# A change to a kernel

A Trainium2 kernel in Tile for eight cores. Each change is traced through the code before it is run; then its result is given, and at the end why.

## The inputs

From the reference program:

~~~python
kernel_name = 'mk_adj_resnorm_d2_adj_r2_f175dc'
_drawn_inputs = setup_float32
def setup_float32(seed: int=0):
    np.random.seed(seed)
    _w = jnp.asarray
    def _rec_inputs():
        import jax
        import jax.numpy as jnp
        _gk = jax.random.key(0)
        x = 7.22e-05 + 1 * jax.random.normal(jax.random.fold_in(_gk, 1), (4096, 256), jnp.float32)
        _w = (1.0 + jnp.arange(4096, dtype=jnp.float32)) ** (-0.5)
        _w = _w / _w.mean()
        _pij = jnp.clip(0.00195312 * _w[:, None] * _w[None, :], 0.0, 1.0)
        _a = jax.random.uniform(jax.random.fold_in(_gk, 2), (4096, 4096)) < _pij
        _a = jnp.logical_or(_a, jnp.eye(4096, dtype=bool))
        _af = _a.astype(jnp.float32)
        _af = _af * jax.random.uniform(jax.random.fold_in(_gk, 3), (4096, 4096), jnp.float32, 0.05, 1)
        adj = _af
        return (x, adj)
    x, adj = _rec_inputs()
    def _L0_gnn_setup():
        import jax, jax.numpy as jnp
        import numpy as np
        N, NFEAT, NHID = (8192, 256, 256)
        def _gc_layer(x, adj, W):
            support = adj @ x
            h = jnp.concatenate([x, support], axis=1)
            return h @ W
        key = jax.random.key(0)
        k1, k2, k3, k4 = jax.random.split(key, 4)
        x = jax.random.normal(k1, (N, NFEAT), dtype=jnp.float32)
        adj = jax.random.uniform(k2, (N, N), dtype=jnp.float32)
        stdv1 = 1.0 / np.sqrt(NHID)
        W1 = jax.random.uniform(k3, (2 * NFEAT, NHID), dtype=jnp.float32, minval=-stdv1, maxval=stdv1)
        W2 = jax.random.uniform(k4, (2 * NHID, NHID), dtype=jnp.float32, minval=-stdv1, maxval=stdv1)
        return {'x': x, 'adj': adj, 'W1': W1, 'W2': W2}
    _L0_gnn_all = _L0_gnn_setup()
    _L0_gnn_in = {k: v for k, v in _L0_gnn_all.items() if k in ('W1', 'W2')}
    del _L0_gnn_all
    def _L1_gnn_setup():
        import jax, jax.numpy as jnp
        import numpy as np
        N = 4096
        D_IN = 256
        D_OUT = 256
        EDGE_P = 0.004
        def _xavier_uniform(key, fan_in, fan_out):
            bound = np.sqrt(6.0 / (fan_in + fan_out))
            return jax.random.uniform(key, (fan_in, fan_out), jnp.float32, -bound, bound)
        key = jax.random.key(0)
        kx, ks, kw, ku = jax.random.split(key, 4)
        x = jax.random.normal(kx, (N, D_IN), dtype=jnp.float32)
        S = (jax.random.uniform(ks, (N, N), dtype=jnp.float32) < EDGE_P).astype(jnp.float32)
        W = _xavier_uniform(kw, D_IN, D_OUT)
        U = _xavier_uniform(ku, D_OUT, D_OUT)
        return {'x': x, 'S': S, 'W': W, 'U': U}
    _L1_gnn_all = _L1_gnn_setup()
    _L1_gnn_in = {k: v for k, v in _L1_gnn_all.items() if k in ('W', 'U')}
    del _L1_gnn_all
    return {'x': x, 'adj': adj, 'L0_gnn_W1': _L0_gnn_in['W1'], 'L0_gnn_W2': _L0_gnn_in['W2'], 'L1_gnn_W': _L1_gnn_in['W'], 'L1_gnn_U': _L1_gnn_in['U']}
def setup_float32(seed=0):
    import zlib
    import numpy as np
    out = dict(_drawn_inputs(seed))
    spreads = {}
    factors = {}
    for name, (base, spread) in spreads.items():
        noise = np.random.default_rng([zlib.crc32(name.encode()), seed]).standard_normal(out[name].shape)
        drawn = base * np.exp(spread * noise) if base else spread * noise
        out[name] = jnp.asarray(drawn.astype(out[name].dtype))
    for name, factor in factors.items():
        out[name] = (out[name] * factor).astype(out[name].dtype)
    return out
def setup_inputs():
    return {k: jnp.asarray(v).astype(jnp.bfloat16) for k, v in setup_float32(0).items()}
~~~

## The kernel

This version passes the check below.

~~~python
import contextlib
import concourse.bass as bass
import concourse.tile as tile
from concourse import mybir
from concourse.masks import make_identity
BF = mybir.dt.bfloat16
F32 = mybir.dt.float32
ALU = mybir.AluOpType
ACTF = mybir.ActivationFunctionType
ENG = mybir.EngineType
NEG = -1.0e30
EPS = 1e-5
GROUPS = [list(range(8))]
def input_shard_spec():
    return {"adj": (("core_a", "core_b", "hbm"), None)}
def kernel(tc, ins, outs):
    nc = tc.nc
    x, adj, out = ins["x"], ins["adj"], outs[0]
    pid_sp = nc.sync.partition_id()
    pid_dve = nc.vector.partition_id()
    pid_pool = nc.gpsimd.partition_id()
    with contextlib.ExitStack() as st:
        const = st.enter_context(tc.tile_pool(name="const", bufs=1))
        big = st.enter_context(tc.tile_pool(name="big", bufs=1))
        work = st.enter_context(tc.tile_pool(name="work", bufs=2))
        small = st.enter_context(tc.tile_pool(name="small", bufs=4))
        pa = st.enter_context(tc.tile_pool(name="pa", bufs=1, space=bass.MemoryType.PSUM))
        pt = st.enter_context(tc.tile_pool(name="pt", bufs=2, space=bass.MemoryType.PSUM))
        po = st.enter_context(tc.tile_pool(name="po", bufs=2, space=bass.MemoryType.PSUM))
        ident = const.tile([128, 128], BF, name="ident")
        make_identity(nc, ident[:])
        mone = const.tile([128, 2], F32, name="mone")
        nc.vector.memset(mone[:], -1.0)
        mhalf = const.tile([128, 2], F32, name="mhalf")
        nc.vector.memset(mhalf[:], -0.5)
        A = [[big.tile([128, 2, 1024], BF, name="A%d%d" % (h, c), tag="abuf", bufs=8) for c in range(4)] for h in range(2)]
        Ad = const.tile([128, 4, 128], BF, name="Ad")
        X = [big.tile([128, 16, 256], BF, name="X%d" % h, tag="xx%d" % h) for h in range(2)]
        AT = big.tile([128, 32, 512], BF, name="AT")
        MB = [big.tile([128, 4096], BF, name="MB%d" % t, tag="mb%d" % t) for t in range(4)]
        H1p = [big.tile([128, 2, 8, 256], BF, name="H1%d" % h, tag="h1%d" % h) for h in range(2)]
        H1 = [H1p[s // 2][:, s % 2] for s in range(4)]
        X1p = [big.tile([128, 2, 8, 2, 128], BF, name="X1T%d" % h, tag="xx%d" % h) for h in range(2)]
        X1T = [X1p[c // 2][:, c % 2] for c in range(4)]
        HR = [big.tile([128, 2, 8, 256], BF, name="HR%d" % h, tag="hr%d" % h) for h in range(2)]
        xl = const.tile([128, 4, 256], BF, name="xl")
        W1 = const.tile([128, 4, 256], BF, name="W1")
        W2 = const.tile([128, 4, 256], BF, name="W2")
        Wt = const.tile([128, 2, 256], BF, name="Wt")
        Ut = const.tile([128, 2, 256], BF, name="Ut")
        UT = const.tile([128, 2, 256], BF, name="UT")
        WT = const.tile([128, 2, 256], BF, name="WT")
        V = const.tile([128, 2, 256], BF, name="V")
        Am = const.tile([128, 2, 256], BF, name="Am")
        y1 = const.tile([128, 4, 256], F32, name="y1")
        x1b = const.tile([128, 4, 256], BF, name="x1b")
        ob = const.tile([128, 4, 256], BF, name="ob")
        hl = const.tile([128, 4, 256], BF, name="hl", tag="hl")
        xlT = const.tile([128, 2, 512], BF, name="xlT")
        hlT = const.tile([128, 2, 512], BF, name="hlT")
        x1T = const.tile([128, 4, 2, 128], BF, name="x1T")
        qT = const.tile([128, 4, 2, 128], BF, name="qT")
        def load_a(h, c0, c1):
            return nc.sync.dma_start(out=A[h][c0 // 1024][:, :, c0 % 1024:(c1 - 1) % 1024 + 1],
                                     in_=adj[h * 256:(h + 1) * 256, c0:c1].rearrange("(t p) c -> p t c", p=128))
        def load_at(h, c0, c1):
            nc.sync.dma_start_transpose(out=AT[:, c0 // 128:c1 // 128, h * 256:(h + 1) * 256],
                                        in_=adj[h * 256:(h + 1) * 256, c0:c1])
        def after(inst, *others):
            for o in others:
                tc.add_manual_dep(inst.ins, o.ins.name, mybir.DependencyInfo(
                    mybir.DependencyClass.Sync, mybir.DependencyReason.DATA), reason="dma order")
        def load_x(c0, c1):
            nc.sync.dma_start(out=X[c0 // 2048][:, c0 % 2048 // 128:((c1 - 1) % 2048 + 1) // 128, :],
                              in_=x[c0:c1, :].rearrange("(k p) f -> p k f", p=128))
        def load_w(dst, name):
            return nc.sync.dma_start(out=dst[:], in_=ins[name].rearrange("(k p) f -> p k f", p=128))
        with tc.manual_schedule(engines={ENG.SP}):
            for c in range(8):
                load_a(0, c * 512, c * 512 + 512)
                if c < 7:
                    load_x(c * 512, c * 512 + 512)
            load_x(3584, 3840)
            load_x(3840, 4096)
            nc.sync.dma_start(out=xl[:], in_=x[bass.ds(pid_sp * 512, 512), :].rearrange("(t p) f -> p t f", p=128))
            load_w(W1, "L0_gnn_W1")
            load_at(1, 0, 512)
            load_at(1, 512, 1536)
            load_at(1, 1536, 2816)
            load_at(1, 2816, 4096)
            load_w(Ut, "L1_gnn_U")
            load_w(Wt, "L1_gnn_W")
            for t in range(4):
                nc.sync.dma_start(out=Ad[:, t, :], in_=adj[t * 128:(t + 1) * 128, bass.ds(pid_sp * 512 + t * 128, 128)])
        def gc_rows(t, selfT, supT, W):
            p = po.tile([128, 256], F32, name="hrow", tag="o")
            for f in range(2):
                nc.tensor.matmul(p[:], selfT[:, f, t * 128:(t + 1) * 128], W[:, f, :], start=(f == 0), stop=False)
            for f in range(2):
                nc.tensor.matmul(p[:], supT[f], W[:, 2 + f, :], start=False, stop=(f == 1))
            return p
        def transpose_rows(src, dst, t0, nt):
            tp = pt.tile([128, 2, nt, 128], BF, name="tpr", tag="tp")
            for f in range(2):
                for t in range(nt):
                    nc.tensor.transpose(tp[:, f, t, :], src[:, t0 + t, f * 128:(f + 1) * 128], ident[:])
            nc.vector.tensor_copy(out=dst[:, :, t0 * 128:(t0 + nt) * 128].rearrange("p f (t i) -> p f t i", t=nt), in_=tp[:])
        def ln_stats(src):
            mv = small.tile([128, 2], F32, name="mv")
            stats = small.tile([128, 6], F32, name="stats")
            ve = small.tile([128, 1], F32, name="ve")
            rstd = small.tile([128, 1], F32, name="rstd")
            nc.vector.bn_stats(out=stats[:], in_=src)
            nc.vector.bn_aggr(out=mv[:], in_=stats[:])
            nc.vector.tensor_scalar(out=ve[:], in0=mv[:, 1:2], scalar1=EPS, scalar2=None, op0=ALU.add)
            nc.gpsimd.tensor_tensor(out=rstd[:], in0=ve[:], in1=mhalf[:, 0:1], op=ALU.pow)
            return mv, rstd
        def ln_apply(dst, src, mv, rstd):
            nc.vector.tensor_scalar(out=dst, in0=src, scalar1=mv[:, 0:1], scalar2=rstd[:],
                                    op0=ALU.subtract, op1=ALU.mult)
        with tc.manual_schedule(engines={ENG.PE, ENG.DVE, ENG.Activation, ENG.Pool}):
            acc2 = {}
            def layer2(s, t):
                if s == 0:
                    acc2[t] = pa.tile([128, 512], F32, name="acc2_%d" % t, offset=t * 2048)
                for r in range(8):
                    for f in range(2):
                        nc.tensor.matmul(acc2[t][:, f * 128:(f + 1) * 128], H1[s][:, r, f * 128:(f + 1) * 128],
                                         AT[:, r * 4 + s, t * 128:(t + 1) * 128],
                                         start=(s == 0 and r == 0 and f == 0), stop=(s == 3 and r == 7), skip_group_check=True)
            def wtr(src, dst):
                tp = pt.tile([128, 2, 2, 128], BF, name="tpw", tag="tp")
                for a in range(2):
                    for b in range(2):
                        nc.tensor.transpose(tp[:, b, a, :], src[:, a, b * 128:(b + 1) * 128], ident[:])
                nc.scalar.copy(out=dst[:].rearrange("p b (a i) -> p b a i", a=2), in_=tp[:])
            with tc.collective(replica_groups=GROUPS, shared_outs=[h_[:] for h_ in H1p], sems=4) as cc:
                acc1 = {}
                def tr1(h, g):
                    tp = pt.tile([128, 4, 2, 128], BF, name="tpa", tag="tp")
                    for kk in range(4):
                        for t in range(2):
                            nc.tensor.transpose(tp[:, kk, t, :], A[h][g // 2][:, t, (g % 2 * 4 + kk) * 128:(g % 2 * 4 + kk + 1) * 128], ident[:])
                    dst = AT[:, g * 4:g * 4 + 4, h * 256:(h + 1) * 256]
                    src = tp[:].rearrange("p k t i -> p k (t i)")
                    if g % 2 == 0:
                        nc.vector.tensor_copy(out=dst, in_=src)
                    else:
                        nc.scalar.copy(out=dst, in_=src)
                def mm1(h, g):
                    if g == 0:
                        acc1[h] = pa.tile([128, 2, 256], F32, name="acc1_%d" % h, offset=(2 + h) * 2048)
                    for k in range(g * 4, g * 4 + 4):
                        for f in range(2):
                            nc.tensor.matmul(acc1[h][:, f, :], X[k // 16][:, k % 16, f * 128:(f + 1) * 128],
                                             AT[:, k, h * 256:(h + 1) * 256], start=(k == 0 and f == 0), stop=(k == 31),
                                             skip_group_check=True)
                def evac1(h):
                    s = work.tile([128, 2, 256], BF, name="supT", tag="supT")
                    nc.vector.tensor_copy(out=s[:, 0, :], in_=acc1[h][:, 0, :])
                    nc.scalar.copy(out=s[:, 1, :], in_=acc1[h][:, 1, :])
                    return s
                def rows1(h, s):
                    for tt in range(2):
                        t = 2 * h + tt
                        p = gc_rows(t, xlT, [s[:, f, tt * 128:(tt + 1) * 128] for f in range(2)], W1)
                        if tt == 0:
                            nc.vector.tensor_scalar(out=hl[:, t, :], in0=p[:], scalar1=0.0, scalar2=None, op0=ALU.max)
                        else:
                            nc.scalar.activation(hl[:, t, :], p[:], ACTF.Relu)
                        inc = cc.remote_dma_broadcast_einops(H1[t], hl[:, t, :], remote_sem=cc.sems[t],
                                                             repeat="R p f -> S p R f")
                        cc.wait_inc(cc.sems[t], inc, acquire=[H1[t]])
                nc.vector.memset(qT[:], 0.0)
                wu = po.tile([128, 512], F32, name="wu", tag="o")
                for i in range(7):
                    nc.tensor.matmul(wu[:], qT[:, 0, 0, :], qT[:, 0:2].rearrange("p t f i -> p (t f i)"), start=True, stop=True)
                tr1(0, 0)
                for g in range(7):
                    tr1(0, g + 1)
                    mm1(0, g)
                mm1(0, 7)
                s0 = evac1(0)
                transpose_rows(xl, xlT, 0, 4)
                mm1(1, 0)
                rows1(0, s0)
                last_x1 = cc.last_trigger
                for g in range(1, 7):
                    mm1(1, g)
                transpose_rows(hl, hlT, 0, 2)
                mm1(1, 7)
                s1 = evac1(1)
                wtr(Ut, UT)
                rows1(1, s1)
                wtr(Wt, WT)
                layer2(0, 0)
            with tc.manual_schedule(engines={ENG.SP}):
                for c in range(4):
                    i = load_a(1, c * 1024, c * 1024 + 1024)
                    if c == 0:
                        after(i, last_x1)
                load_w(W2, "L0_gnn_W2")
            def wprep(lT, rr, dst):
                for a in range(2):
                    p = po.tile([128, 256], F32, name="wp", tag="o")
                    for b in range(2):
                        nc.tensor.matmul(p[:], lT[:, b, a * 128:(a + 1) * 128], rr[:, b, :], start=(b == 0), stop=(b == 1))
                    nc.scalar.copy(out=dst[:, a, :], in_=p[:])
            def mask(t):
                for c in range(4):
                    mask_piece(t, c)
                mask_diag(t)
            def mask_piece(t, c):
                nc.vector.tensor_scalar(out=MB[t][:, c * 1024:(c + 1) * 1024], in0=A[t // 2][c][:, t % 2, :],
                                        scalar1=0.0, scalar2=NEG, op0=ALU.is_le, op1=ALU.mult)
            def mask_diag(t):
                tmp = work.tile([128, 128], F32, name="dtmp", tag="y", bufs=2)
                nc.vector.tensor_tensor(out=tmp[:], in0=Ad[:, t, :], in1=ident[:], op=ALU.add)
                nc.vector.tensor_scalar(out=MB[t][:, bass.ds(pid_dve * 512 + t * 128, 128)], in0=tmp[:],
                                        scalar1=0.0, scalar2=NEG, op0=ALU.is_le, op1=ALU.mult)
            sup2 = {}
            def evac2(t):
                sup2[t] = work.tile([128, 2, 128], BF, name="sup2", tag="sup2")
                nc.scalar.copy(out=sup2[t][:], in_=acc2[t][:, 0:256].rearrange("p (f i) -> p f i", f=2))
            lnp = {}
            def rows2(t):
                p = gc_rows(t, hlT, [sup2[t][:, f, :] for f in range(2)], W2)
                nc.vector.scalar_tensor_tensor(out=y1[:, t, :], in0=p[:], scalar=0.0, in1=xl[:, t, :],
                                               op0=ALU.max, op1=ALU.add)
                lnp[t] = ln_stats(y1[:, t, :])
            def apply2(t):
                ln_apply(x1b[:, t, :], y1[:, t, :], *lnp[t])
            hr = const.tile([128, 4, 256], BF, name="hr", tag="hl")
            def q_hr(t):
                p = po.tile([128, 2, 128], F32, name="qp", tag="o")
                for g in range(2):
                    for f in range(2):
                        nc.tensor.matmul(p[:, g, :], Am[:, f, g * 128:(g + 1) * 128], x1T[:, t, f, :],
                                         start=(f == 0), stop=(f == 1))
                nc.scalar.copy(out=qT[:, t], in_=p[:])
                p = po.tile([128, 256], F32, name="hrp", tag="o")
                for f in range(2):
                    nc.tensor.matmul(p[:], x1T[:, t, f, :], Wt[:, f, :], start=(f == 0), stop=(f == 1))
                nc.scalar.copy(out=hr[:, t, :], in_=p[:])
            for t in range(1, 4):
                layer2(0, t)
            mask(0)
            transpose_rows(hl, hlT, 2, 2)
            mask(1)
            layer2(1, 0)
            wprep(UT, WT, V)
            layer2(1, 1)
            wprep(WT, V, Am)
            layer2(1, 2)
            layer2(1, 3)
            for c in range(4):
                mask_piece(2, c)
                mask_piece(3, c)
            mask_diag(2)
            mask_diag(3)
            ms, mx, sp = {}, {}, {}
            def scores(t, c):
                if c == 0:
                    mx[t] = small.tile([128, 4], F32, name="mx")
                ms[t, c] = big.tile([128, 8, 128], F32, name="ms", tag="abuf", bufs=8)
                p = sp[t, c] = pa.tile([128, 8, 128], F32, name="scp%d%d" % (t, c), offset=(len(sp) % 2) * 4096)
                for rr in range(2):
                    rs = slice(rr * 4, rr * 4 + 4)
                    for f in range(2):
                        nc.tensor.matmul(p[:, rs, :], qT[:, t, f, :], X1T[c][:, rs, f, :], start=(f == 0), stop=(f == 1))
            def ttr(t, c):
                mbv = MB[t][:].rearrange("p (r c i) -> p r c i", r=8, c=4)
                nc.vector.tensor_tensor_reduce(
                    out=ms[t, c][:], in0=sp[t, c][:], in1=mbv[:, :, c, :], scale=1.0, scalar=-3.0e38,
                    op0=ALU.add, op1=ALU.max, accum_out=mx[t][:, c:c + 1])
            with tc.collective(replica_groups=GROUPS, shared_outs=[X1p[0][:], X1p[1][:], HR[0][:], HR[1][:]], sems=8) as cc:
                def x1_send(t):
                    tp = pt.tile([128, 2, 128], BF, name="tpx", tag="tp")
                    for f in range(2):
                        nc.tensor.transpose(tp[:, f, :], x1b[:, t, f * 128:(f + 1) * 128], ident[:])
                    nc.scalar.copy(out=x1T[:, t], in_=tp[:])
                    inc = cc.remote_dma_broadcast_einops(X1T[t], x1T[:, t], remote_sem=cc.sems[t],
                                                         repeat="R p f i -> S p R f i")
                    cc.wait_inc(cc.sems[t], inc, acquire=[X1T[t]])
                def hr_send(t):
                    inc = cc.remote_dma_broadcast_einops(HR[t // 2][:, t % 2], hr[:, t, :], remote_sem=cc.sems[4 + t],
                                                         repeat="R p f -> S p R f")
                    cc.wait_inc(cc.sems[4 + t], inc, acquire=[HR[t // 2][:, t % 2]])
                layer2(2, 0)
                layer2(3, 0)
                evac2(0)
                layer2(2, 1)
                rows2(0)
                apply2(0)
                layer2(3, 1)
                evac2(1)
                layer2(2, 2)
                rows2(1)
                apply2(1)
                x1_send(0)
                layer2(3, 2)
                evac2(2)
                layer2(2, 3)
                rows2(2)
                x1_send(1)
                q_hr(0)
                hr_send(0)
                apply2(2)
                layer2(3, 3)
                evac2(3)
                rows2(3)
                x1_send(2)
                q_hr(1)
                scores(0, 0)
                apply2(3)
                ttr(0, 0)
                q_hr(2)
                x1_send(3)
                scores(0, 1)
                ttr(0, 1)
                q_hr(3)
                hr_send(1)
                hr_send(2)
                hr_send(3)
                for t, c in ((1, 0), (0, 2)):
                    scores(t, c)
                    ttr(t, c)
            es, ls = {}, {}
            PTs = {}
            PTb = [big.tile([128, 4, 8, 128], BF, name="PTb%d" % h, tag="h1%d" % h) for h in range(2)]
            def pt_slot(t, c):
                i = (t * 4 + c) % 13
                if i < 5:
                    PTs[t, c] = work.tile([128, 8, 128], BF, name="PT", tag="PT", bufs=5)[:]
                else:
                    PTs[t, c] = PTb[(i - 5) // 4][:, (i - 5) % 4]
            def softmax(t):
                nm = small.tile([128, 1], F32, name="nm")
                nc.vector.tensor_reduce(out=nm[:], in_=mx[t][:], axis=mybir.AxisListType.X, op=ALU.max, negate=True)
                l = small.tile([128, 4], F32, name="l")
                for c in range(4):
                    e = es[t, c] = work.tile([128, 1024], BF, name="e", tag="e", bufs=8)
                    nc.scalar.activation(e[:], ms[t, c][:].rearrange("p r i -> p (r i)"), ACTF.Exp,
                                         bias=nm[:], accum_out=l[:, c:c + 1])
                    pt_slot(t, c)
                    if t < 3:
                        nc.sync.dma_start_transpose(out=PTs[t, c], in_=e[:])
                ls[t] = l
            def tr(t, c):
                blk = AT[:].rearrange("p (r c) i -> p c r i", c=4)[:, c, :, t * 128:(t + 1) * 128]
                src = PTs[t, c]
                if t == 3:
                    src = pt.tile([128, 8, 128], BF, name="tpe", tag="tp")[:]
                    for r in range(8):
                        nc.tensor.transpose(src[:, r, :], es[t, c][:, r * 128:(r + 1) * 128], ident[:])
                nc.vector.tensor_tensor(out=PTs[t, c], in0=src, in1=blk, op=ALU.mult)
            ot = {}
            rls = {}
            def recip(t):
                l2 = small.tile([128, 2], F32, name="l2")
                ll = small.tile([128, 1], F32, name="ll")
                rls[t] = small.tile([128, 1], F32, name="rl")
                nc.gpsimd.tensor_tensor(out=l2[:], in0=ls[t][:, 0:2], in1=ls[t][:, 2:4], op=ALU.add)
                nc.gpsimd.tensor_tensor(out=ll[:], in0=l2[:, 0:1], in1=l2[:, 1:2], op=ALU.add)
                nc.gpsimd.tensor_tensor(out=rls[t][:], in0=ll[:], in1=mone[:, 0:1], op=ALU.pow)
            def post(t):
                y = work.tile([128, 256], F32, name="y", tag="y", bufs=2)
                nc.vector.scalar_tensor_tensor(out=y[:], in0=ot[t][:], scalar=rls[t][:], in1=x1b[:, t, :], op0=ALU.mult, op1=ALU.add)
                return y, ln_stats(y[:])
            def post2(t, y, st_):
                ln_apply(ob[:, t, :], y[:], *st_)
            fin = contextlib.ExitStack()
            OB = []
            def open_out():
                OBp = [big.tile([128, 2, 8, 256], BF, name="OB%d" % t, tag="mb%d" % t) for t in range(2)]
                OB.extend(OBp[t // 2][:, t % 2] for t in range(4))
                return fin.enter_context(tc.collective(replica_groups=GROUPS, shared_outs=[o_[:] for o_ in OBp], sems=5))
            def send_out(t):
                inc = cc.remote_dma_broadcast_einops(OB[t], ob[:, t, :], remote_sem=cc.sems[t],
                                                     repeat="R p f -> S p R f")
                cc.wait_inc(cc.sems[t], inc, acquire=[OB[t]])
                nc.sync.dma_start(out=out[:, :].rearrange("(r t p) f -> t p r f", t=4, p=128)[t], in_=OB[t])
            for t in range(4):
                dg = AT[:, :, t * 128:(t + 1) * 128][:, bass.ds(pid_pool * 4 + t, 1), :].rearrange("p o i -> p (o i)")
                nc.gpsimd.tensor_tensor(out=dg, in0=dg, in1=ident[:], op=ALU.add)
            scores(0, 3)
            ttr(0, 3)
            softmax(0)
            queue = [(t, c) for t in (1, 2, 3) for c in range(4)][1:]
            lag = []
            def drain(n):
                while len(lag) > n:
                    t, c = lag.pop(0)
                    ttr(t, c)
                    if c == 3:
                        softmax(t)
            def fill():
                if queue:
                    lag.append(queue.pop(0))
                    scores(*lag[-1])
                    drain(1)
                else:
                    drain(0)
            for i in range(4):
                fill()
            drain(0)
            tr(0, 0)
            fill()
            pend = None
            for i in range(16):
                t, g = i // 4, i % 4
                if g == 0:
                    ot[t] = po.tile([128, 256], F32, name="o", tag="o")
                if i < 7:
                    tr((i + 1) // 4, (i + 1) % 4)
                elif i < 14:
                    if i == 7:
                        tr(2, 0)
                    tr((i + 2) // 4, (i + 2) % 4)
                if i == 1:
                    recip(0)
                fill()
                for r in range(8):
                    nc.tensor.matmul(ot[t][:], PTs[t, g][:, r, :], HR[g // 2][:, g % 2, r, :],
                                     start=(g == 0 and r == 0), stop=(g == 3 and r == 7))
                if g == 0 and t > 0:
                    pend = post(t - 1)
                if g == 1 and t > 0:
                    post2(t - 1, *pend)
                    recip(t)
                    if t == 1:
                        cc = open_out()
                    send_out(t - 1)
            post2(3, *post(3))
            halves = []
            for h in range(2):
                ps = slice(h * 64, h * 64 + 64)
                inc = cc.remote_dma_broadcast_einops(OB[3][ps], ob[ps, 3, :], remote_sem=cc.sems[3 + h],
                                                     repeat="R p f -> S p R f")
                halves.append((ps, inc))
            for h, (ps, inc) in enumerate(halves):
                cc.wait_inc(cc.sems[3 + h], inc, acquire=[OB[3][ps]])
                nc.sync.dma_start(out=out[:, :].rearrange("(r t p) f -> t p r f", t=4, p=128)[3, ps], in_=OB[3][ps])
            fin.close()
~~~

## The check

Each version is built for the chip and then run in the instruction-level simulator with its race detector on. The run must end, and the outputs must be finite and agree with the reference within bounds. A version can fail by a data race, a semaphore race, a deadlock, NaN or inf, wrong values, a read of memory that it has not written, or a refusal by the build. The simulator fills memory that was never written with NaN and refuses most reads of bytes that still belong to an earlier tile. Tile gives a tile its slot at its first write; tiles of one tag take their slots in the order in which the code first writes them, while other ready work may be reordered; a deadlock over slots is found when the kernel is built.

## Change 1, to the kernel above

~~~diff
--- before.py
+++ after.py
@@ -2,6 +2,7 @@
 import concourse.bass as bass
 import concourse.tile as tile
 from concourse import mybir
+from concourse.libnrt import PhysicalAddress, get_dma_mask_from_physical, logical_to_physical_core_id
 from concourse.masks import make_identity
 BF = mybir.dt.bfloat16
 F32 = mybir.dt.float32
@@ -375,10 +376,17 @@
                 OBp = [big.tile([128, 2, 8, 256], BF, name="OB%d" % t, tag="mb%d" % t) for t in range(2)]
                 OB.extend(OBp[t // 2][:, t % 2] for t in range(4))
                 return fin.enter_context(tc.collective(replica_groups=GROUPS, shared_outs=[o_[:] for o_ in OBp], sems=5))
+            def phys_of(arm, rank):
+                return logical_to_physical_core_id(arm.logical - arm.logical % 8 + rank, arm.node_id_4, trn_type="TRN2")
             def send_out(t):
-                inc = cc.remote_dma_broadcast_einops(OB[t], ob[:, t, :], remote_sem=cc.sems[t],
-                                                     repeat="R p f -> S p R f")
-                cc.wait_inc(cc.sems[t], inc, acquire=[OB[t]])
+                for arm in tc.SwitchCoreId([ENG.Pool], n=128):
+                    me, root = arm.logical % 8, phys_of(arm, 0)
+                    pa_ = PhysicalAddress.from_phys(root)
+                    cc.remote_dma(OB[t][:, me, :], ob[:, t, :], remote_sem=cc.sems[t], pid=pa_.pnc, routing_id=pa_.rid,
+                                  dma_engine_mask=get_dma_mask_from_physical(int(arm) % 128, root))
+                    if me == 0:
+                        total = sum(get_dma_mask_from_physical(phys_of(arm, r), root).bit_count() for r in range(8))
+                        cc.wait_inc(cc.sems[t], total, acquire=[OB[t]])
                 nc.sync.dma_start(out=out[:, :].rearrange("(r t p) f -> t p r f", t=4, p=128)[t], in_=OB[t])
             for t in range(4):
                 dg = AT[:, :, t * 128:(t + 1) * 128][:, bass.ds(pid_pool * 4 + t, 1), :].rearrange("p o i -> p (o i)")
@@ -432,13 +440,5 @@
                         cc = open_out()
                     send_out(t - 1)
             post2(3, *post(3))
-            halves = []
-            for h in range(2):
-                ps = slice(h * 64, h * 64 + 64)
-                inc = cc.remote_dma_broadcast_einops(OB[3][ps], ob[ps, 3, :], remote_sem=cc.sems[3 + h],
-                                                     repeat="R p f -> S p R f")
-                halves.append((ps, inc))
-            for h, (ps, inc) in enumerate(halves):
-                cc.wait_inc(cc.sems[3 + h], inc, acquire=[OB[3][ps]])
-                nc.sync.dma_start(out=out[:, :].rearrange("(r t p) f -> t p r f", t=4, p=128)[3, ps], in_=OB[3][ps])
+            send_out(3)
             fin.close()
~~~

### Trace

1. Hunks in order.
   - The import adds `PhysicalAddress`, `get_dma_mask_from_physical` and `logical_to_physical_core_id`. It touches no memory.
   - `phys_of` is a host-side helper. `send_out(t)` replaces the broadcast into `OB[t]` with a per-core switch on Pool. Each core issues one `remote_dma` of `ob[:, t, :]` into `OB[t][:, me, :]` at rank 0. The wait on `cc.sems[t]` sits under `if me == 0:`. The SP store of `OB[t]` into `out` stays outside the switch.
   - The tail drops the two 64-partition sends on `cc.sems[3]` and `cc.sems[4]`, with both waits and both stores, and calls `send_out(3)`.

2. Names. `phys_of(arm, rank)` computes `arm.logical - arm.logical % 8 + rank`. For logical 0 the base is 0; for logical 5 it is 0 and `me` is 5; for logical 7, `me` is 7; for logical 13 the base is 8 and `me` is 5. So `root` is the first core of each group of eight. `pa_` does not shadow the pool `pa`. The signatures of the imported functions, `remote_dma` and `SwitchCoreId` are not among the printed lines, so their acceptance by the build stays open. Nothing printed contradicts the call.

3. Shapes. `OBp[h]` is `[128, 2, 8, 256]`, so `OB[t]` is `[128, 8, 256]` and `OB[t][:, me, :]` is `[128, 256]`. `ob[:, t, :]` is also `[128, 256]`, both BF. For `me = 0` the slice is 0, for `me = 3` it is 3, for `me = 7` it is 7. The eight senders write disjoint slices of the root's tile. On the root, the store's view `(r t p) f -> t p r f` at `[t]` is `[128, 8, 256]`, with `r` equal to the sender's rank. Block t of rank r is rows `r*512 + t*128` onward, which matches `xl[:, t]`. The layout is right on the root.

4. Semaphore count on the root. Can the wait pass early? Each sender uses the mask from its own physical core to the root, and `total` sums `bit_count()` of those same masks over ranks 0 to 7. The sum is consistent if each engine in the mask posts one increment. The Trainium skill's DMA page says each participating engine's last write to the semaphore is ordered after that engine's data, and that only the full count means everything landed. Whether `remote_dma` posts exactly one per mask bit is not printed. As every sender contributes to one full total, a partial passing would need a count the printed lines do not show.

5. Semaphore reuse. `sems=5` is kept. The calls use `cc.sems[0]`, `[1]`, `[2]`, `[3]`, once each, and index 4 is now idle. The removed tail waits on 3 and 4 went with the sends that raised them. No wait is left without an increment. On ranks 1 to 7 `cc.sems[t]` receives no increment, and those ranks do not wait either, so no hang arises there.

6. Order of the sends. `send_out(0)` is called at i = 5, after `post2(0, ...)` writes `ob[:, 0, :]`; `send_out(1)` at i = 9; `send_out(2)` at i = 13; `send_out(3)` follows `post2(3, *post(3))`. The source is written before each send. Only row t of `ob` is read and it is never rewritten, so a late read by the DMA meets no overwrite inside the kernel.

7. Neighbours on Pool. `recip(t)` comes before the switch in each trip, and `ln_stats` of a later trip puts its `pow` after it. A Pool wait on the root for `cc.sems[0]` could hold later Pool work there. Could it form a cycle? The other ranks' sends of block 0 carry only their own block 0, and no later cross-rank data is needed after the second collective. The root's wait therefore likely ends. Cost only.

8. What does a non-root core read? On rank 5 the arm runs `cc.remote_dma(OB[t][:, 5, :], ...)`, whose destination is rank 0's memory. Then `me == 0` is false, so neither `wait_inc` nor its `acquire=[OB[t]]` executes. After the switch, without condition, comes `nc.sync.dma_start(out=..., in_=OB[t])`. This runs on rank 5 as well, and reads all of rank 5's local `OB[t]`, 8 x 256 BF per partition.

9. Who writes those bytes on rank 5? In the old code all eight ranks broadcast into every rank's `OB[t]`. In the new code the only writers of any `OB[t]` name `pid=pa_.pnc` and `routing_id=pa_.rid` of `root`. Rank 5's own slice 5 is not written locally either. So on ranks 1 to 7 no write to `OB[t]` occurs under that name, for t = 0, 1, 2 or 3.

10. What lies there? `OBp[0]` uses tag `mb0` and `OBp[1]` uses `mb1`, each `bufs=1`. Both slots are 8192 bytes per partition: `MB[t]` is 4096 BF, and `OBp` is 2 x 8 x 256 = 4096 BF. They held `MB[0]` and `MB[1]`, filled by `mask_piece` and `mask_diag` with 0 or -1e30. The first `ttr` trips read them, and they then pass to `OBp`. Rank 5's store at `send_out(0)` therefore reads bytes whose last writer was the mask of tile `MB0`. They are not fresh NaN bytes, so NaN is not the likely form; either the simulator refuses the read as an earlier tile's data, or rank 5's `out` receives mask values.

11. Could something else close this? Is the store perhaps dropped off the root? Its line is indented outside the `for arm` loop and has no `tc.If`. Does entry into the collective with `shared_outs` mark the whole tile as written? No printed line shows it writing data; in the old code the `acquire` after a wait did that job. Does the check look at rank 0's output alone? That is not printed; if so wrong values on the others might go unseen, but a refused read would still stop the run.

12. Other places. A PSUM bank conflict: no PSUM line changed. Space: no new tile. The tail now waits once for 128 partitions instead of twice for 64, and the store covers the same rows.

13. Weighing. The root's path looks sound: slices, count and order agree. On seven ranks the store reads `OB[t]` without any write to it, in bytes last owned by `MB[0]` and `MB[1]`; it happens on every schedule and is met first at `send_out(0)`. The forecast is a refused read of another tile's data. Wrong values on those ranks come second, and refusal of the unseen helper calls third. A pass remains possible if only rank 0 counts and collective outputs are treated as owned.

Verdict before the run: it reads memory that it has not written, or goes out of bounds (chance of passing: 23 in 100).

### Result

The version read memory that it had not written, or went out of bounds.

~~~text
concourse.bass_interp.WorkerFailure: Worker process crashed during simulation: 2 (exit code 1), 3 (exit code 1), 4 (exit code 1), 6 (exit code 1), 7 (exit code 1), 8 (exit code 1)
Worker 2 raised RuntimeError: Attempt to read data for sbuf tensor OB0_1203 (id: 131) accessed memory that's potentially conflicting with
- MB0_142 (line 41, id: 21)
(The other workers' errors are in this exception's `raised`, and on stderr.)
~~~

## Trying a fix

Steps 8 to 10 hold. Worker 2's refused read of `OB0_1203` over `MB0_142` is the unconditional SP store of `OB[t]` on a core that received nothing. The store must run only in the root's arm, behind its count. Pool issues it, because the switch names Pool alone.

~~~diff
--- before.py
+++ after.py
@@ -388,5 +388,5 @@
                         total = sum(get_dma_mask_from_physical(phys_of(arm, r), root).bit_count() for r in range(8))
                         cc.wait_inc(cc.sems[t], total, acquire=[OB[t]])
-                nc.sync.dma_start(out=out[:, :].rearrange("(r t p) f -> t p r f", t=4, p=128)[t], in_=OB[t])
+                        nc.gpsimd.dma_start(out=out[:, :].rearrange("(r t p) f -> t p r f", t=4, p=128)[t], in_=OB[t])
             for t in range(4):
                 dg = AT[:, :, t * 128:(t + 1) * 128][:, bass.ds(pid_pool * 4 + t, 1), :].rearrange("p o i -> p (o i)")
~~~

Only the root, which receives all eight slices, now reads `OB[t]`, and a dependent inside its arm waits for that arm's full count. All four blocks use the helper, so the tail is mended too. The other ranks leave their `out` unwritten; a check that compares every rank would fail there. A plain Pool DMA inside an arm is the second risk. Both are smaller than the fault removed. Chance of passing: 66 in 100.

The patched version passed the check.

The pass confirms that confining the store to the root's arm removes the refused read, and that the check needs no write of `out` on the other ranks; the patched version was not run on a chip. The patch cures the fault and keeps the gather to rank 0. It gives up the SP issue of the store: on the root, later Pool work now queues behind a store that waits for all senders. `sems=5` still has an idle slot.

## Why change 1 failed

The deciding rule, that bytes of an earlier tile may not be read, comes from the check's text. In the kernel before the change the unconditional broadcast filled all eight slices on every core, and `acquire=[OB[t]]` held the store until they had landed.

On a chip (not run) those cores would store old mask bytes, likely without stopping; whether their `out` counts is not printed, so harm is unclear.

The trace in hindsight. The forecast was right. Steps 8 to 10 decided it.

Step 5, "receives no increment, and those ranks do not wait either", is false. The store follows the join, so it waits for the largest announced count, and the join pads the other arms up to it. That no hang arises still holds. Step 8 carries the same slip in "neither `wait_inc` nor its `acquire=[OB[t]]` executes": after the join the `acquire` orders rank 5's store too, but it writes no bytes there, so the step's conclusion stands.

Step 7, "A Pool wait on the root", is false of the failing version: `wait_inc` by default only declares a count and holds no engine.

Step 11, "the `acquire` after a wait did that job", is false: the broadcasts wrote the data, and `acquire` only ordered the reads.

Step 10's open alternative is settled as a refusal. Steps 2 and 4 rested on unprinted helpers; the message shows the build accepted them, and the patched version, which keeps the same count, ran to its end with it. The second-ranked wrong values would likely not have failed the check, since the patched version passes with `out` unwritten on ranks 1 to 7.

To carry over. When a broadcast into every core is replaced by pushes to one root, check each unconditional reader of the destination on the other cores and ask who writes those bytes there, especially when the tile reuses a tag's slot.
